# A change to a kernel

A Trainium2 kernel in raw Bass. Each change is traced through the code before it is run; then its result is given, and at the end why.

## The inputs

The reference program's inputs, by name, type and shape:

~~~text
L0_attn_a_x: float32 [8, 512, 128]
L0_attn_a_Wq: float32 [128, 128]
L0_attn_a_Wk: float32 [128, 32]
L0_attn_a_Wv: float32 [128, 32]
L0_attn_a_Wo: float32 [128, 128]
L0_attn_b_w_qkv: float32 [128, 3072]
L0_attn_b_w_out: float32 [1024, 128]
L0_attn_b_ln_g: float32 [128]
L0_attn_b_ln_b: float32 [128]
L0_attn_b_mem_beta: float32 [1, 16, 1, 1]
L0_ffn_gate_w: float32 [128, 8]
L0_ffn_gate_b: float32 [8]
L0_ffn_w1: float32 [8, 128, 512]
L0_ffn_b1: float32 [8, 512]
L0_ffn_w2: float32 [8, 512, 128]
L0_ffn_b2: float32 [8, 128]
L1_attn_a_W_in: float32 [128, 128]
L1_attn_a_b_in: float32 [128]
L1_attn_a_B_mat: float32 [128, 16]
L1_attn_a_C_mat: float32 [16, 128]
L1_attn_a_W_B: float32 [128, 128]
L1_attn_a_b_B: float32 [128]
L1_attn_a_W_D: float32 [128, 128]
L1_attn_a_b_D: float32 [128]
L1_attn_a_W_out: float32 [128, 128]
L1_attn_a_b_out: float32 [128]
L1_attn_a_W_ig: float32 [128, 16]
L1_attn_a_b_ig: float32 [16]
L1_attn_a_W_fg: float32 [128, 16]
L1_attn_a_b_fg: float32 [16]
L1_attn_a_gamma: float32 [128]
L1_attn_a_beta: float32 [128]
L1_attn_b_time_decay: float32 [128]
L1_attn_b_time_first: float32 [128]
L1_attn_b_time_mix_k: float32 [1, 1, 128]
L1_attn_b_time_mix_v: float32 [1, 1, 128]
L1_attn_b_time_mix_r: float32 [1, 1, 128]
L1_attn_b_W_key: float32 [128, 128]
L1_attn_b_W_value: float32 [128, 128]
L1_attn_b_W_receptance: float32 [128, 128]
L1_attn_b_W_output: float32 [128, 128]
L1_ffn_w_gate: int32 [384, 128]
L1_ffn_w_up: int32 [384, 128]
L1_ffn_w_down: int32 [128, 384]
~~~

## The kernel

This version passes the check below. Parts that the changes do not touch are left out, as marked.

~~~python
from contextlib import ExitStack
import math
import numpy as np
import concourse.bass as bass
from concourse import mybir
P = 128
B, T = 8, 512
N = B * T
F32, BF16 = mybir.dt.float32, mybir.dt.bfloat16
I32 = mybir.dt.int32
ALU, ACT, AX = mybir.AluOpType, mybir.ActivationFunctionType, mybir.AxisListType
HID = 384
HC = HID // P
FREE = 2
ONE = 1
def start_counters(sp, counters, freed=None, count=0):
# ... lines 17 to 20 left out
def batch(b):
    return bass.ds(b * T, T) if not isinstance(b, int) else slice(b * T, b * T + T)
def pair_of(p):
    return slice(2 * p * T, 2 * p * T + 2 * T)
PAIRS = B // 2
def read_results(sp, s, batches):
    for b in batches:
        sp.dma_start(s.rs[:, batch(b)].rearrange("p (n f) -> p n f", n=4),
                     s.moe_out[SPARE + b * T:SPARE + b * T + T, :].rearrange("(n p) f -> p n f", p=P)).then_inc(s.read_back[b], 16)
def turn_arrived(pe, s, b, count, bank):
    pe.wait_ge(s.read_back[b], count)
    for n in range(4):
        i = 4 * b + n
        mm = pe.transpose(bank[:, n * P:(n + 1) * P], s.rs[:, i * P:(i + 1) * P], s.ident)
    return mm
def norm_pe(pe, s, done, between=None, before_last=None, arrive=None):
    first = done // 2
    def centers(p):
        if arrive:
            arrive(p)
        if p > 1:
            pe.wait_ge(s.normed, ONE + done + 2 * (p - 1))
        for u in range(2):
            mm = pe.matmul(s.bank(2 * (p % 2) + u), s.cent[:, :], s.x[:, batch(2 * p + u)], start=True, stop=True)
        mm.then_inc(s.cent_ready, 1)
    def variances(p):
        pe.wait_ge(s.squared, ONE + first + p + 1)
        if p > 1:
            pe.wait_ge(s.logged, ONE + first + p - 1)
        for u in range(2):
            mm = pe.matmul(s.bank(4 + 2 * (p % 2) + u), s.avg[:, :], s.rs[:, batch(2 * p + u)], start=True, stop=True)
        mm.then_inc(s.var_ready, 1)
    centers(0)
    centers(1)
    variances(0)
    variances(1)
    centers(2)
    centers(3)
    if between:
        between()
    variances(2)
    if before_last:
        before_last()
    variances(3)
    pe.wait_ge(s.normed, ONE + done + B)
EPS = 1e-5
def norm_act(act, s, done, between=None, twice=False):
    first = done // 2
    scale, bias = (1.0 + EPS, s.eps[:, 1:2]) if twice else (1.0, s.eps[:, 0:1])
    act.preload_act_table_set("natural_log_exp_and_others")
    def squares(p):
        act.wait_ge(s.cent_ready, ONE + first + p + 1)
        act.activation(s.rs[:, pair_of(p)], s.psum[:, 2 * (p % 2):2 * (p % 2) + 2, :].rearrange("p u t -> p (u t)"),
                       ACT.Square).then_inc(s.squared, 1)
    def roots(p):
        act.wait_ge(s.var_ready, ONE + first + p + 1)
        act.activation(s.rs[:, pair_of(p)], s.psum[:, 4 + 2 * (p % 2):6 + 2 * (p % 2), :].rearrange("p u t -> p (u t)"),
                       ACT.Ln, bias=bias, scale=scale).then_inc(s.logged, 1)
        act.wait_ge(s.logged, ONE + first + p + 1)
        act.activation(s.rs[:, pair_of(p)], s.rs[:, pair_of(p)], ACT.Exp, scale=-0.5).then_inc(s.rstd_ready, 1)
    squares(0)
    squares(1)
    roots(0)
    roots(1)
    squares(2)
    squares(3)
    if between:
        between()
    roots(2)
    roots(3)
def norm_dve(dve, s, done, between=None, arrive=None):
    first = done // 2
    if arrive:
        arrive(0)
        arrive(1)
    for p in range(PAIRS):
        if p == 2 and between:
            between()
        dve.wait_ge(s.rstd_ready, ONE + first + p + 1)
        dve.tensor_tensor(s.xn[:, pair_of(p)], s.psum[:, 2 * (p % 2):2 * (p % 2) + 2, :].rearrange("p u t -> p (u t)"),
                          s.rs[:, pair_of(p)], ALU.mult).then_inc(s.normed, 2)
        if arrive and p + 2 < PAIRS:
            arrive(p + 2)
def tail_layer(nc, s, ctx, done, tag):
# ... lines 105 to 111 left out
    centered, squared, var_ready, logged, rstd_ready, normed = (
# ... lines 113 to 115 left out
    arrived, result_added = sem("arrived"), sem("result_added")
    consts, folded, fold_kept, zeroed = sem("consts"), sem("folded"), sem("fold_kept"), sem("zeroed")
# ... lines 118 to 134 left out
    S = 16
# ... lines 136 to 138 left out
    xn = {SSM: f32(T), FFN1: f32(T), RWKV: xn_row[:, 1:T + 1], FFN2: f32(T)}
# ... lines 140 to 212 left out
    if s.last:
        @block.sync
        def _(sp):
            read_results(sp, s, range(2, B))
            for b in range(B):
                sp.wait_ge(added[FFN2], ONE + b + 1)
                sp.dma_start(s.out[:, batch(b)], s.x[:, batch(b)]).then_inc(s.stored, 16)
            sp.wait_ge(s.stored, 16 * B)
    @block.tensor
    def _(pe):
# ... lines 223 to 227 left out
        def fold():
            pe.wait_ge(consts, ONE + 4)
# ... lines 230 to 234 left out
            last = take("fold", 2)
# ... lines 236 to 241 left out
            pe.matmul(last[:, P + 2:P + 3], s.cent, s.b_out, start=False, stop=True).then_inc(folded, 1)
        def center(layer, b):
# ... lines 244 to 246 left out
            else:
                pe.wait_ge(result_added, ONE + b + 1)
            pe.matmul(take("center", layer, b), s.cent, s.x[:, batch(b)], start=True, stop=True).then_inc(centered[layer], 1)
        def arrive(b):
            turn_arrived(pe, s, b, 32, take("arrived", b)).then_inc(arrived, 1)
        def variance(layer, b):
            bank = take("variance", layer, b)
            pe.wait_ge(squared[layer], ONE + b + 1)
            pe.matmul(bank, s.avg, r[layer], start=True, stop=True).then_inc(var_ready[layer], 1)
        def gates(b):
            bank = take("gates", b)
            pe.wait_ge(fold_kept, ONE + 7)
            pe.wait_ge(normed[SSM], ONE + b + 1)
            pe.matmul(bank, gates_f, xn[SSM], start=True, stop=True).then_inc(gates_ready, 1)
# ... lines 261 to 270 left out
        def variance2(b):
            bank = take("variance2", b)
            pe.wait_ge(squared2, ONE + b + 1)
            pe.matmul(bank, s.avg, r2, start=True, stop=True).then_inc(var2_ready, 1)
        def gates_and_ups(layer, b, parts=range(HC)):
            pe.wait_ge(normed[layer], ONE + b + 1)
# ... lines 277 to 336 left out
    def _(pool):
        def add_beta(b):
            pool.wait_ge(centered[SSM], ONE + b + 1)
            pool.tensor_tensor(s.x[:, batch(b)], s.x[:, batch(b)], s.beta.to_broadcast([P, T]), ALU.add).then_inc(beta_added, 1)
# ... lines 341 to 356 left out
    def _(act):
        def square(layer, b):
            act.wait_ge(centered[layer], ONE + b + 1)
            act.wait_ge(normed[layer], ONE + b)
            act.activation(r[layer], bank_of("center", layer, b), ACT.Square).then_inc(squared[layer], 1)
        def roots(layer, b):
            act.wait_ge(var_ready[layer], ONE + b + 1)
            act.activation(r[layer], bank_of("variance", layer, b), ACT.Ln, bias=s.eps[:, 0:1]).then_inc(logged[layer], 1)
            act.wait_ge(logged[layer], ONE + b + 1)
            act.activation(r[layer], r[layer], ACT.Exp, scale=-0.5).then_inc(rstd_ready[layer], 1)
        def keep_gates(b):
# ... lines 368 to 370 left out
            act.activation(ig, bank[0:S, :], ACT.Tanh, bias=half_b[0], scale=0.5).then_inc(gates_kept, 1)
            act.activation(fg, bank[32:32 + S, :], ACT.Tanh, bias=half_b[1], scale=0.5).then_inc(gates_kept, 1)
            act.activation(bx, bank[64:64 + S, :], ACT.Identity, bias=half_b[2], scale=0.5).then_inc(bx_kept, 1)
# ... lines 374 to 382 left out
        def keep_recept(b):
            act.wait_ge(recept_ready, ONE + b + 1)
            act.wait_ge(num_ready, ONE + b)
            act.activation(rec, bank_of("recept", b), ACT.Tanh, scale=0.5).then_inc(r_kept, 1)
        def tanh(b):
            act.wait_ge(pre_ready, ONE + b + 1)
            act.wait_ge(post_ready, ONE + b)
            act.activation(th, bank_of("pre", b), ACT.Tanh, bias=b_Df).then_inc(tanhed, 1)
        def weights(b):
            act.wait_ge(exponents, ONE + 3 * b + 3)
            act.wait_ge(before_ready, ONE + b + 1)
            act.activation(E, E, ACT.Exp).then_inc(exped, 1)
        def square2(b):
            act.wait_ge(post_ready, ONE + b + 1)
            act.wait_ge(scaled, ONE + b)
            act.activation(r2, bank_of("post", b), ACT.Square, bias=b_yc).then_inc(squared2, 1)
        def roots2(b):
            act.wait_ge(var2_ready, ONE + b + 1)
            act.activation(r2, bank_of("variance2", b), ACT.Ln, bias=s.eps[:, 0:1]).then_inc(logged2, 1)
            act.wait_ge(logged2, ONE + b + 1)
            act.activation(r2, r2, ACT.Exp, scale=-0.5).then_inc(rstd2_ready, 1)
        def invert(b):
            act.wait_ge(den_ready, ONE + b + 1)
            act.activation(den, den, ACT.Ln).then_inc(den_log, 1)
            act.wait_ge(den_log, ONE + b + 1)
            act.activation(den, den, ACT.Exp, scale=-1.0).then_inc(inv_ready, 1)
        act.preload_act_table_set("natural_log_exp_and_others")
        act.activation(w_pos, s.time_decay, ACT.Exp).then_inc(consts, 1)
        for rnd in range(ROUNDS):
# ... lines 412 to 416 left out
            for layer in (SSM, RWKV, FFN1, FFN2):
                if on[layer]:
                    roots(layer, b[layer])
            if live(rnd, OUT):
                invert(rnd - OUT)
            act.preload_act_table_set("silu_and_others")
# ... lines 423 to 438 left out
            act.preload_act_table_set("natural_log_exp_and_others")
# ... lines 440 to 444 left out
    def _(dve):
        def fold():
# ... lines 447 to 455 left out
            dve.tensor_copy(gates_w[:, 0:S], s.W_ig).then_inc(consts, 1)
            dve.tensor_copy(gates_w[:, 32:32 + S], s.W_fg).then_inc(consts, 1)
            dve.tensor_copy(bx_w[:, 64:64 + S], s.B_mat).then_inc(consts, 1)
            dve.wait_ge(consts, ONE + 4)
# ... lines 460 to 466 left out
            last = bank_of("fold", 2)
            dve.tensor_copy(gates_f, last[:, 0:P]).then_inc(fold_kept, 1)
            dve.tensor_tensor(b_Df, last[:, P + 1:P + 2], s.b_D, ALU.add).then_inc(fold_kept, 1)
            dve.tensor_copy(b_yc, last[:, P + 2:P + 3]).then_inc(fold_kept, 1)
            dve.scalar_tensor_tensor(gates_b, last[:, P:P + 1], 0.0, s.b_gates, ALU.add, ALU.add).then_inc(fold_kept, 1)
            dve.wait_ge(fold_kept, ONE + 6)
            for n in range(3):
                last = dve.tensor_scalar(half_b[n], gates_b[32 * n:32 * n + S, :], 0.5, None, ALU.mult)
            last.then_inc(fold_kept, 1)
        def product(layer, b):
            dve.wait_ge(rstd_ready[layer], ONE + b + 1)
# ... lines 478 to 483 left out
            dve.tensor_tensor(xn[layer], bank_of("center", layer, b), r[layer], ALU.mult).then_inc(normed[layer], 1)
        def difference(b):
            dve.wait_ge(normed[RWKV], ONE + b + 1)
            dve.wait_ge(zeroed, ONE + 6)
            dve.tensor_tensor(delta, xn[RWKV], before_x, ALU.subtract).then_inc(delta_ready, 1)
# ... lines 489 to 545 left out
        def add_arrived(b):
            dve.wait_ge(arrived, ONE + b + 1)
            dve.tensor_tensor(s.x[:, batch(b)], s.x[:, batch(b)], bank_of("arrived", b), ALU.add).then_inc(result_added, 1)
        def add_wkv(b):
            dve.wait_ge(wkv_out, ONE + b + 1)
            dve.tensor_tensor(s.x[:, batch(b)], s.x[:, batch(b)], bank_of("wkv_out", b), ALU.add).then_inc(added[RWKV], 1)
        def add_down(layer, b):
            dve.wait_ge(down_ready[layer], ONE + b + 1)
            dve.tensor_tensor(s.x[:, batch(b)], s.x[:, batch(b)], bank_of("down", layer, b), ALU.add).then_inc(added[layer], 1)
        def add_ssm(b):
# ... lines 556 to 559 left out
            dve.scalar_tensor_tensor(s.x[:, batch(b)], t_ssm, s.gamma, s.x[:, batch(b)], ALU.mult, ALU.add).then_inc(added[SSM], 1)
# ... lines 561 to 602 left out
        dve.wait_ge(added[FFN2], ONE + B)
HEADS, KV, HD = 16, 4, 8
# ... lines 605 to 607 left out
def gqa_layer(nc, s, ctx, done, tag):
# ... lines 609 to 651 left out
    QUADS, LAG = B * KV, 13
# ... lines 653 to 655 left out
    for Q in range(QUADS):
        last = Q == QUADS - 1
# ... lines 658 to 665 left out
        if Q % KV == KV - 1:
            placed[8 * Q + (26 if last else 36)] = "back", Q // KV
            placed[8 * Q + (28 if last else 44)] = "out", Q // KV
    assert len(placed) == 2 * QUADS + QUADS - 1 + B - 1 + 3 * B
    misc_use = placed.get
    use = {}
# ... lines 672 to 685 left out
    slot = {name: n for n, name in enumerate(order)}
# ... lines 687 to 691 left out
    def _(sp):
        sp.dma_start(table, s.gqa_tables).then_inc(tables, 16)
        s.load_rest(sp)
        start_counters(sp, s.next_counters, s.freed, done // B)
# ... lines 696 to 751 left out
    def _(pe):
        def first_operands():
            pe.wait_ge(tables, ONE + 16)
            pe.wait_ge(s.normed, ONE + done + 4)
            pe.matmul(misc, Wk, s.xn[:, batch(0)], start=True, stop=True).then_inc(misc_ready, 1)
            pe.matmul(pv, Wq[:, 0, :], s.xn[:, batch(0)], start=True, stop=True).then_inc(misc_ready, 1)
        def first_kept():
            pe.wait_ge(misc_read, ONE + 2)
        norm_pe(pe, s, done, first_operands, first_kept, arrive=lambda p: pe.wait_ge(s.x_loaded[p], 16))
# ... lines 761 to 797 left out
        def misc_work(name, n):
            pe.wait_ge(misc_read, ONE + use[name, n])
            if name == "keys":
                mm = pe.matmul(misc, Wk, s.xn[:, batch(n)], start=True, stop=True)
            elif name == "queries":
                mm = pe.matmul(misc, Wq[:, n % KV, :], s.xn[:, batch(n // KV)], start=True, stop=True)
# ... lines 804 to 808 left out
            elif name == "values":
                for a in range(TILES):
                    mm = pe.matmul(misc[:, 32 * a:32 * a + 32], s.xn[:, n * T + a * P:n * T + (a + 1) * P], s.Wv,
# ... lines 812 to 824 left out
        pe.wait_ge(s.normed, ONE + done + B)
# ... lines 826 to 837 left out
    def _(act):
        def keep_keys(b):
# ... lines 840 to 843 left out
            act.activation(k_high_part, misc, ACT.Copy, scale=k_high).then_inc(k_kept, 1)
            act.wait_ge(k_kept, ONE + 2 * b + 2)
            act.sem_inc(misc_read, 1)
        def keep_queries(Q, bank=misc):
# ... lines 848 to 850 left out
            act.activation(q_raw, bank, ACT.Identity, bias=slopes[:, Q % KV:Q % KV + 1],
                           scale=HD ** -0.5).then_inc(q_kept, 1)
            act.activation(q_high_part, bank, ACT.Copy, scale=q_high).then_inc(q_kept, 1)
            act.wait_ge(q_kept, ONE + 2 * Q + 2)
            act.sem_inc(misc_read, 1)
        def weights(n):
# ... lines 857 to 859 left out
            act.activation(E[:, kt % 2, r, :], bank_of("exp", n), ACT.Exp).then_inc(exped, 1)
# ... lines 861 to 874 left out
        norm_act(act, s, done, first_operands)
# ... lines 876 to 890 left out
    def _(dve):
# ... lines 892 to 911 left out
        norm_dve(dve, s, done, first_keys)
# ... lines 913 to 947 left out
        def add_out(b):
            dve.wait_ge(misc_ready, ONE + use["out", b] + 1)
            dve.tensor_tensor(s.x[:, batch(b)], s.x[:, batch(b)], misc, ALU.add).then_inc(x_added, 1)
# ... lines 951 to 975 left out
def infini_layer(nc, s, ctx, done, tag):
# ... lines 977 to 980 left out
    restart_set, arrived, result_added = sem("restart_set"), sem("arrived"), sem("result_added")
    consts, beta_ready, beta_math, affine = sem("consts"), sem("beta_ready"), sem("beta_math"), sem("affine")
# ... lines 983 to 1004 left out
    UT, US, UNITS, QT = 256, 8, 2 * B, 128
# ... lines 1006 to 1009 left out
    D = f32(2 * 512).rearrange("p (i s n) -> p i s n", i=2, s=2)
# ... lines 1011 to 1030 left out
    sm = s.rs[:, 0:2 * T].rearrange("p (j n) -> p j n", j=2)
    o = s.rs[:, 2 * T:4 * T].rearrange("p (s i n) -> p s i n", s=2, i=2)
    oT = s.rs[:, 4 * T:8 * T].rearrange("p (c t) -> p c t", c=CH)
# ... lines 1034 to 1038 left out
    xa_of = lambda u: streams(s.xn[:, :], u)
    seg_of = lambda u, t: s.xn[:, (t // 4 * 4 + u // 4) * T + u % 4 * QT + t % 4 * SEG:][:, 0:SEG]
    KEY, QUERY = 0, 1
    tok = lambda t: slice(t * SEG, (t + 1) * SEG)
    part = lambda g: slice(32 * g, 32 * g + 32)
    half = lambda e: slice(64 * e, 64 * e + 64)
# ... lines 1045 to 1050 stand in the diff
        return ONE + u // 4 * per_pair + n
    def chunk(u, c):
        return 2 * (u % 4) + c
    LAST = 7
    def moves(u, c):
# ... lines 1056 to 1071 left out
    place = {use: n for n, use in enumerate(turns)}
    turn_bank = lambda *use: s.bank(TURNS[place[use] % 2])
# ... lines 1074 to 1081 left out
        if what == "densities":
            return den_turned, cnt(u, 1, 1)
        return x_added, cnt(u, 1, 1)
    yield counters
# ... lines 1086 to 1092 stand in the diff
                m = chunk(u, c)
                if m == LAST:
                    continue
                sp.wait_ge(state_ready, cntp(u, 7, m))
                for i in range(1 + c):
                    sp.wait_ge(d_ready, cnt(u, 4, 2 * c + i + 1))
                    for st in range(2):
                        for g in range(G):
                            sp.dma_start(dch[64 * st + 32 * i:64 * st + 32 * i + 32, 256 * g:256 * g + 256],
# ... lines 1102 to 1116 stand in the diff
                mm = pe.matmul(s.psum[:, PR + n % 2, UT * k:UT * k + UT], w_of(KEY if n % 2 else QUERY, n // 2 * 2 + k),
                               xa_of(u), start=True, stop=True)
            mm.then_inc(projected, 1)
        def take(*use):
# ... lines 1121 to 1129 left out
        def scores(u, j, free):
            pe.wait_ge(roped, cnt(u, 8, 4 * j + 4))
            pe.wait_ge(*free)
            for t in range(US):
                for g in range(G):
                    p, k = 2 * j + g // 2, g % 2
                    mm = pe.matmul(s.psum[part(g), PQ + j, 64 * t:64 * t + 64], tq[:, p, k, tok(t)],
                                   kb[:, p % 2, US * k + t, :, :], start=True, stop=True)
            mm.then_inc(scored, 1)
# ... lines 1139 to 1148 left out
        def gram(u, c, free):
            pe.wait_ge(*free)
            for st in range(2):
                t = 4 * st + 2 * c
                for j in range(2):
                    for g in range(G):
                        for e in range(2):
                            a = 128 * st + 64 * j
                            mm = pe.matmul(s.psum[part(g), PQ + e, a:a + 64].rearrange("p (z k) -> p z k", z=2),
# ... lines 1158 to 1160 left out
        def recall(bank, u, c, z):
            for st in range(2):
                for i in range(2):
                    for j in range(2):
                        for g in range(G):
                            a = 256 * i + 128 * j
                            mm = pe.matmul(s.psum[part(g), bank + st, a:a + P],
# ... lines 1168 to 1171 left out
        def recall_keys(u, c):
            pe.wait_ge(state_kept, cntp(u, 7, chunk(u, c)))
            pe.wait_ge(d_ready, cnt(u, 4, 2 * c))
            recall(KB, u, c, KEY).then_inc(recalled, 1)
        def inner(bank, u, c, z, fresh):
            for st in range(2):
                for j in range(2):
                    for e in range(2):
                        for g in range(G):
                            a = 256 + 128 * j + 64 * e
                            mm = pe.matmul(s.psum[part(g), bank + st, a:a + ID], GR[part(g), c, e, st, j, z, :],
# ... lines 1183 to 1185 left out
        def inner_keys(u, c):
            pe.wait_ge(gram_kept, cnt(u, 2, c + 1))
            pe.wait_ge(d_ready, cnt(u, 4, 2 * c + 1))
            inner(KB, u, c, KEY, chunk(u, c) == 0).then_inc(inner_ready, 1)
        def recall_queries(u, c, free):
            pe.wait_ge(*free)
            if chunk(u, c):
                pe.wait_ge(state_kept, cntp(u, 7, chunk(u, c)))
                recall(PQ, u, c, QUERY)
        def inner_queries(u, c):
            pe.wait_ge(turned, cnt(u, 2, 2))
            pe.wait_ge(v_kept, cnt(u, 4, 4))
            for st in range(2):
                for i in range(2):
                    t = 4 * st + 2 * c + i
                    for j in range(2):
                        for e in range(2):
                            for g in range(G):
                                a = 256 * i + 128 * j + 64 * e
                                pe.matmul(s.psum[part(g), PQ + st, a:a + ID], PT[part(g), j, t, e, :],
# ... lines 1206 to 1210 left out
            inner(PQ, u, c, QUERY, False).then_inc(q_ready, 1)
# ... lines 1212 to 1216 left out
        def update_state(u, c):
# ... lines 1218 to 1222 left out
            for k in range(CH):
                for e in range(2):
                    for st in range(2):
                        j, g = k // G, k % G
                        a = 256 * g + (2 * j + e) * ID
                        mm = pe.matmul(s.psum[half(e), KB + st, ID * k:ID * k + ID],
# ... lines 1229 to 1239 left out
        def out_projected(u):
            pe.wait_ge(ot_kept, cnt(u, 4, 4))
            bank = take("projected", u)
            for k in range(CH):
# ... lines 1244 to 1261 stand in the diff
            gram(u, 1, (gram_kept, cnt(u, 2, 1)))
            project(u + 1, 2)
            values(u + 1, 0)
            if m:
# ... lines 1266 to 1268 left out
            project(u + 1, 3)
# ... lines 1270 to 1273 left out
            project(u + 1, 4)
            inner_queries(u, 0)
            project(u + 1, 5)
# ... lines 1277 to 1279 left out
            project(u + 1, 6)
            scores(u + 1, 0, (o_kept, cnt(u, 2, 1)))
            out_turned(u, 0, 1)
            recall_keys(u, 1)
            project(u + 1, 7)
            values(u + 1, 2)
            inner_keys(u, 1)
            if u + 2 < UNITS:
                project(u + 2, 0)
# ... lines 1289 to 1291 left out
            if u + 2 < UNITS:
                project(u + 2, 1)
# ... lines 1294 to 1296 left out
            scores(u + 1, 1, (o_kept, cnt(u, 2, 2)))
# ... lines 1298 to 1300 left out
        def closing_step(u):
# ... lines 1302 to 1313 left out
            out_turned(u, 0, 1)
            recall_keys(u, 1)
            recall_queries(u, 1, (o_kept, cnt(u, 2, 1)))
            inner_keys(u, 1)
            inner_queries(u, 1)
# ... lines 1319 to 1324 stand in the diff
        closing_step(UNITS - 1)
    @block.scalar
# ... lines 1327 to 1333 stand in the diff
                           scale=-1.0).then_inc(relued, 1)
            act.wait_ge(relued, cnt(u, 8, n + 1))
            act.activation(ebuf[:, n % 2, :, :], ebuf[:, n % 2, :, :], ACT.Exp, scale=-1.0).then_inc(exped, 1)
        def values_kept(u, n):
# ... lines 1338 to 1342 left out
        def grams_kept(u, c):
            act.wait_ge(gram_ready, cnt(u, 2, c + 1))
            act.wait_ge(q_ready, cnt(u, 2, 0))
            act.activation(GR[:, c, :, :, :, :, :].rearrange("p e s j z k -> p e (s j z k)"), s.psum[:, PQ:PQ + 2, 0:256],
# ... lines 1347 to 1360 left out
        def second_half_placed(u):
            act.wait_ge(d_ready, cnt(u, 4, 2))
            act.wait_ge(state_ready, cntp(u, 7, chunk(u, 0)))
            for st in range(2):
                for g in range(G):
                    last = act.activation(dch[64 * st + 32:64 * st + 64, 256 * g:256 * g + 256], D[part(g), 1, st, :], ACT.Copy)
            last.then_inc(d_placed, 1)
# ... lines 1368 to 1376 stand in the diff
            exponent(0, 6)
            exponent(0, 7)
            softmax_exp(0, 0)
            exponent(1, 0)
            exponent(1, 1)
        def step(u):
# ... lines 1383 to 1385 left out
            exponent(u + 1, 2)
# ... lines 1387 to 1390 left out
            exponent(u + 1, 3)
            keys_kept(u, 1, 0)
            keys_kept(u, 1, 1)
            exponent(u + 1, 4)
            second_half_placed(u)
            exponent(u + 1, 5)
            values_kept(u + 1, 1)
            out_kept(u, 0, 0)
            exponent(u + 1, 6)
            out_kept(u, 0, 1)
            exponent(u + 1, 7)
            values_kept(u + 1, 2)
            if u + 2 < UNITS:
                exponent(u + 2, 0)
            values_kept(u + 1, 3)
            softmax_exp(u + 1, 0)
            if u + 2 < UNITS:
                exponent(u + 2, 1)
            out_kept(u, 1, 0)
            out_kept(u, 1, 1)
        def closing_step(u):
# ... lines 1412 to 1415 left out
                for st in range(2):
                    keys_kept(u, n, st)
            second_half_placed(u)
            out_kept(u, 0, 0)
# ... lines 1420 to 1425 stand in the diff
        closing_step(UNITS - 1)
    @block.gpsimd
    def _(pool):
        pool.sem_inc(s.freed, 1)
        def rope(u, n):
# ... lines 1431 to 1439 left out
            else:
                if p > 1:
                    pool.wait_ge(scored, cnt(u, 2, 1))
                for e in range(2):
                    last = pool.tensor_tensor(kb[half(e), p % 2, :, e, :],
                                              ktmp[half(e), p % 2, :, :].rearrange("p c (t k) -> p (c t) k", k=SEG),
                                              rot[half(e), 1, :, :].rearrange("p c (t k) -> p (c t) k", k=SEG), ALU.add)
                last.then_inc(roped, 1)
# ... lines 1448 to 1456 left out
        pool.memset(zexp, 0.0).then_inc(consts, 1)
        pool.memset(kb, 0.0).then_inc(consts, 1)
        pool.memset(state, 0.0).then_inc(consts, 1)
        pool.wait_ge(consts, ONE + 4)
# ... lines 1461 to 1480 left out
    def _(dve):
        dve.memset(restart, 1.0).then_inc(restart_set, 1)
        dve.wait_ge(restart_set, ONE + 1)
        dve.memset(restart[:, :, 0], 0.0).then_inc(consts, 1)
        dve.wait_ge(beta_ready, ONE + 2)
        dve.tensor_scalar(betas[:, 0, :], betas[:, 0, :], 1e-20, None, ALU.max).then_inc(beta_math, 1)
        dve.wait_ge(beta_math, ONE + 1)
        dve.reciprocal(betas[:, 2, :], betas[:, 0, :]).then_inc(beta_math, 1)
# ... lines 1489 to 1503 stand in the diff
            p = n // 2
            cos = s.rope_cos[:, QT * (u % 4):QT * (u % 4) + QT].unsqueeze(1).to_broadcast([P, 4, QT])
            both = lambda a: a.rearrange("p c (s t) -> p (c s) t", s=2)
            dve.wait_ge(relued, cnt(u, 8, n + 1))
            if n == 0:
                dve.wait_ge(scored, cnt(u, 2, 0))
            dve.wait_ge(roped, max(ONE, cnt(u, 8, n - 1)))
            dve.tensor_tensor(both(ktmp[:, p % 2, :, :] if n % 2 else tq[:, p, :, :]), both(pair), cos, ALU.mult).then_inc(cos_ready, 1)
            dve.stream_shuffle(rot[:, n % 2, :, :].rearrange("p c t -> p (c t)"), s.bank(PR + n % 2), SWAP).then_inc(rot_ready, 1)
            if n == 0 and u > 1:
                dve.wait_ge(q_ready, cnt(u - 1, 2, 0))
            dve.wait_ge(exped, cnt(u, 8, n + 1))
            dve.scalar_tensor_tensor(skq[:, u % 2, KEY if n % 2 else QUERY, 2 * p:2 * p + 2, :], pair, 0.0, ebuf[:, n % 2, :, :],
                                     ALU.max, ALU.add).then_inc(elu_ready, 1)
# ... lines 1518 to 1549 left out
        def row_maxima(u, j):
            dve.wait_ge(scored, cnt(u, 2, j + 1))
            dve.scalar_tensor_tensor(grid(sm[:, j, :]), grid(s.bank(PQ + j)), ID ** -0.5,
# ... lines 1553 to 1568 left out
        def chain(u, c, i):
# ... lines 1570 to 1584 left out
            dve.tensor_tensor(heads(D[:, i, :, :]), heads(s.psum[:, KB:KB + 2, 256 * i:256 * i + 256]),
# ... lines 1586 to 1589 left out
        def states_added(u, c):
# ... lines 1591 to 1593 left out
            for e in range(2):
                old = state[half(e), :, :, 64 * e:64 * e + 64]
                change = s.psum[half(e), KB:KB + 2, :].rearrange("p s (c n) -> p s c n", c=CH)
                if m:
                    last = dve.tensor_tensor(old, old, change, ALU.add)
                else:
                    last = dve.tensor_copy(old, change)
            last.then_inc(state_kept, 1)
        def out_weighed(u, c):
# ... lines 1603 to 1606 left out
            dve.tensor_tensor(heads(o.rearrange("p s i n -> p s (i n)")), heads(s.psum[:, PQ:PQ + 2, :]),
                              aq[:, u % 2, :, :].rearrange("p (s t) q -> p s t q", s=2)[:, :, 2 * c:2 * c + 2, :]
                              .rearrange("p s t q -> p s (t q)").unsqueeze(3).to_broadcast([P, 2, US, ID]),
                              ALU.mult).then_inc(o_kept, 1)
        def add_out(u):
# ... lines 1612 to 1618 stand in the diff
            row_maxima(0, 0)
            take_projection(0, 6)
# ... lines 1621 to 1626 stand in the diff
            take_projection(u + 1, 0)
            if u:
                add_out(u - 1)
            row_weights(u, 0)
            take_projection(u + 1, 1)
# ... lines 1632 to 1636 left out
            take_projection(u + 1, 2)
            chain(u, 0, 1)
            take_projection(u + 1, 3)
            sum_keys(u + 1, 1)
            take_projection(u + 1, 4)
            out_weighed(u, 0)
            take_projection(u + 1, 5)
# ... lines 1644 to 1647 left out
            take_projection(u + 1, 6)
            chain(u, 1, 1)
            take_projection(u + 1, 7)
# ... lines 1651 to 1657 left out
        def closing_step(u):
# ... lines 1659 to 1664 left out
            chain(u, 0, 1)
            out_weighed(u, 0)
            states_added(u, 0)
            chain(u, 1, 0)
# ... lines 1669 to 1674 stand in the diff
        closing_step(UNITS - 1)
        dve.wait_ge(x_added, ONE + UNITS)
E, MC = 8, 4
B1, B2 = 2 * MC * P, 2 * MC * P + MC
# ... lines 1679 to 1687 left out
def moe_layer(nc, s, ctx, done, tag):
# ... lines 1689 to 1705 left out
    TP = TOK // PAIRS
# ... lines 1707 to 1731 left out
    moe_in = s.moe_in[done // B // 2]
# ... lines 1733 to 1735 left out
    both = lambda a: a.rearrange("p u t -> p (u t)")
    cent_banks = lambda p: s.psum[:, 2:4, :] if p in (1, 2) else s.psum[:, 0:2, :]
    var_banks = s.psum[:, 4:6, :]
# ... lines 1739 to 1745 left out
    first_pair = done // 2
    @block.sync
    def _(sp):
        sp.dma_start(experts, s.expert_w).then_inc(weights_in, 16)
        start_counters(sp, s.next_counters, s.freed, done // B)
# ... lines 1751 to 1759 left out
        with sp.Fori(0, TILES_MOE // 2) as pair:
            t = pair * 2
            rows_next = [row_of(t + (u + 2)) for u in range(2)]
            for u in range(2):
                sp.wait_ge(ids_kept, ONE + pair + 1)
# ... lines 1765 to 1771 stand in the diff
            if p == 2:
                pe.wait_ge(s.normed, ONE + done + 4)
            if p == 3:
                pe.wait_ge(tokens_scaled, ONE + 2)
            for u in range(2):
                mm = pe.matmul(cent_banks(p)[:, u, :], s.cent[:, :], s.x[:, batch(2 * p + u)], start=True, stop=True)
            mm.then_inc(s.cent_ready, 1)
        def variances(p):
            pe.wait_ge(s.squared, ONE + first_pair + p + 1)
            if p:
                pe.wait_ge(s.logged, ONE + first_pair + p)
            for u in range(2):
                mm = pe.matmul(var_banks[:, u, :], s.avg[:, :], s.rs[:, batch(2 * p + u)], start=True, stop=True)
            mm.then_inc(s.var_ready, 1)
        def gates(p):
            pe.wait_ge(s.normed, ONE + done + 2 * p + 2)
            if p > 1:
                pe.wait_ge(rows_ready, ONE + p - 1)
            for n in range(TP):
                i = p * TP + n
                mm = pe.matmul(logits(p)[:, n, :], s.xn[:, i * P:(i + 1) * P], s.gate_w, start=True, stop=True)
            mm.then_inc(logits_ready, 1)
        def tokens(p):
            if p == 2:
                pe.wait_ge(s.logged, ONE + first_pair + PAIRS)
            else:
                pe.wait_ge(s.normed, ONE + done + (2, 6, 0, 8)[p])
            for b in (2 * p, 2 * p + 1):
                for n in range(4):
                    i = 4 * b + n
                    mm = pe.transpose(token_bank(b)[:, n * P:(n + 1) * P], s.xn[:, i * P:(i + 1) * P], s.ident)
# ... lines 1803 to 1808 left out
        centers(0)
        centers(1)
        variances(0)
        variances(1)
        gates(0)
        tokens(0)
        centers(2)
        gates(1)
        variances(2)
        pe.wait_ge(constants, ONE + 2)
        ranks(0)
        centers(3)
        variances(3)
# ... lines 1822 to 1829 left out
        pe.wait_ge(tokens_scaled, ONE + B)
# ... lines 1831 to 1837 left out
        with pe.Fori(0, TILES_MOE // 2) as pair:
            t = pair * 2
# ... lines 1840 to 1847 left out
            for u in range(2):
                pe.wait_ge(loaded[u], ONE + pair * 16 + 32)
# ... lines 1850 to 1860 left out
    def _(pool):
        pool.sem_inc(s.freed, 1)
        pool.wait_ge(s.zero_rows, 2 * 16 * ZERO_DMAS)
        for p in range(PAIRS):
# ... lines 1865 to 1871 left out
        with pool.Fori(0, TILES_MOE // 2) as pair:
            t = pair * 2
            pool.wait_ge(ids_ready, ONE + pair + 1)
# ... lines 1875 to 1880 left out
            for u in range(2):
                pool.wait_ge(stored[u], pair * 32 + 32)
                pool.sem_inc(out_free, 1)
    @block.scalar
    def _(act):
        act.preload_act_table_set("natural_log_exp_and_others")
        def squares(p):
            act.wait_ge(s.cent_ready, ONE + first_pair + p + 1)
            act.activation(s.rs[:, pair_of(p)], both(cent_banks(p)), ACT.Square).then_inc(s.squared, 1)
        def roots(p):
            act.wait_ge(s.var_ready, ONE + first_pair + p + 1)
            act.activation(s.rs[:, pair_of(p)], both(var_banks), ACT.Ln, bias=s.eps[:, 0:1]).then_inc(s.logged, 1)
            act.wait_ge(s.logged, ONE + first_pair + p + 1)
            act.activation(s.rs[:, pair_of(p)], s.rs[:, pair_of(p)], ACT.Exp, scale=-0.5).then_inc(s.rstd_ready, 1)
        def exponentials(p):
            act.wait_ge(step, ONE + p * ROUTE + 3)
            act.activation(t0, t0, ACT.Exp).then_inc(exped, 1)
        squares(0)
        squares(1)
        roots(0)
        roots(1)
        squares(2)
        exponentials(0)
        roots(2)
        squares(3)
        exponentials(1)
        roots(3)
        exponentials(2)
        exponentials(3)
        with act.Fori(0, TILES_MOE // 2) as pair:
            t = pair * 2
            for u in range(2):
                act.wait_ge(down_ready, ONE + t)
                act.wait_ge(up_ready, ONE + t * MC + (u * MC + 2))
                for c in range(2):
                    act.activation(h[:, u, c, :], s.bank(2 + 2 * u)[:, c * R:(c + 1) * R], ACT.Relu,
                                   bias=own[:, u, B1 + c:B1 + c + 1]).then_inc(h_act, 1)
    @block.vector
    def _(dve):
# ... lines 1920 to 1928 left out
        def product(p):
            dve.wait_ge(s.rstd_ready, ONE + first_pair + p + 1)
            dve.tensor_tensor(s.xn[:, pair_of(p)], both(cent_banks(p)), s.rs[:, pair_of(p)], ALU.mult).then_inc(s.normed, 2)
# ... lines 1932 to 2009 left out
        for p in range(PAIRS):
# ... lines 2011 to 2017 left out
        n = PAIRS * ROUTE
# ... lines 2019 to 2057 left out
        with dve.Fori(0, TILES_MOE // 2) as pair:
            t = pair * 2
# ... lines 2060 to 2069 left out
            dve.wait_ge(ids_kept, ONE + pair + 1)
            dve.wait_ge(out_free, ONE + t)
            dve.tensor_tensor(ids_i, ids, s.spare_rows.rearrange("p (n m) -> p n m", n=2), ALU.max).then_inc(ids_ready, 1)
            dve.wait_ge(ids_ready, ONE + pair + 1)
# ... lines 2074 to 2087 left out
WEIGHTS, WEIGHT_COLS = _columns(
    [("avg", P), ("cent", P), ("ident", P)]
    + [("w_qkv", 3 * CH * P), ("w_out", CH * P), ("ln_g", 1), ("ln_b", 1), ("mem_beta", 4)]
# ... lines 2091 to 2102 left out
def build(nc, x_in, weights, ints, gqa_tables, expert_w, out, layers):
    with ExitStack() as ctx:
        def sb(name, shape, dt=F32):
            return ctx.enter_context(nc.sbuf_tensor(name, shape, dt))
        def sem(name):
            return ctx.enter_context(nc.semaphore("norm_" + name))
# ... lines 2109 to 2113 left out
        s.avg, s.cent, s.ident = weight("avg"), weight("cent"), weight("ident")
        s.w_qkv, s.w_out, s.ln_g, s.ln_b = weight("w_qkv"), weight("w_out"), weight("ln_g"), weight("ln_b")
# ... lines 2116 to 2125 left out
        s.low_first, s.high_first, s.before, s.ramp = weight("low_first"), weight("high_first"), weight("before"), weight("ramp")
# ... lines 2127 to 2129 left out
        s.xn = sb("xn", [P, N])
        s.rs = sb("rs", [P, N])
        s.sq = sb("sq", [P, 2, T])
        s.eps = sb("eps", [P, 2])
# ... lines 2134 to 2136 left out
        s.psum = ctx.enter_context(nc.psum_tensor("psum", [P, 8, T], F32))
        s.bank = lambda i: s.psum[:, i, :]
        s.cent_ready, s.squared = sem("cent_ready"), sem("squared")
        s.var_ready, s.logged, s.rstd_ready = sem("var_ready"), sem("logged"), sem("rstd_ready")
        s.normed = sem("normed")
        norm_counters = (s.cent_ready, s.squared, s.var_ready, s.logged, s.rstd_ready, s.normed)
# ... lines 2143 to 2148 left out
        consts = ctx.enter_context(nc.semaphore("consts"))
        s.stored = ctx.enter_context(nc.semaphore("stored"))
        s.freed = ctx.enter_context(nc.semaphore("freed"))
        s.x_loaded = [ctx.enter_context(nc.semaphore(f"x_loaded{p}")) for p in range(PAIRS)]
        s.read_back = [ctx.enter_context(nc.semaphore(f"read_back{b}")) for b in range(B)]
        bodies, scopes = [], []
        for n, kind in enumerate(layers):
            scopes.append(ExitStack())
            bodies.append(LAYERS[kind](nc, s, scopes[n], n * B, f"l{n}"))
        counters = next(bodies[0])
        with nc.Block() as block:
            @block.sync
            def _(sp):
                sp.dma_start(w[:, 0:2 * P], weights[:, 0:2 * P]).then_inc(s.loaded, 16)
                for p in range(PAIRS):
# ... lines 2164 to 2168 left out
            def _(dve):
                dve.memset(s.eps[:, 0:1], EPS).then_inc(consts, 1)
                dve.memset(s.eps[:, 1:2], EPS * EPS).then_inc(consts, 1)
                dve.wait_ge(consts, 2)
# ... lines 2173 to 2186 left out
        def dequantise(dve):
            dve.tensor_scalar(wf[:, :], wi, float(np.float32(1.0 / 127.0)), None, ALU.mult).then_inc(consts, 1)
            dve.wait_ge(consts, 3)
        s.load_rest, s.clear_rows, s.rest_there, s.dequantise = load_rest, clear_rows, rest_there, dequantise
        s.out = out
# ... lines 2192 to 2197 stand in the diff
            nc.clear_and_free_semaphores(counters)
            counters = s.next_counters
        nc.all_engine_barrier()
LAYERS = {"tail": tail_layer, "gqa": gqa_layer, "infini": infini_layer,
# ... lines 2202 to 2234 left out
def lay_out(i):
    f = lambda name: np.asarray(i[name])
    x = np.ascontiguousarray(f("L0_attn_a_x").reshape(N, P).T)
    avg = np.full((P, P), 1.0 / P, np.float32)
    col = lambda a: np.concatenate([a.reshape(-1, 1), np.zeros((P - a.size, 1), a.dtype)])
    rows = lambda a: np.concatenate([a, np.zeros((P - a.shape[0], a.shape[1]), a.dtype)])
    parts = {"avg": avg, "cent": np.eye(P, dtype=np.float32) - avg, "ident": np.eye(P, dtype=np.float32)}
    parts["w_qkv"] = f("L0_attn_b_w_qkv")
    parts["w_out"] = f("L0_attn_b_w_out").reshape(CH, P, P).transpose(1, 0, 2).reshape(P, CH * P)
    parts["ln_g"], parts["ln_b"] = col(f("L0_attn_b_ln_g")), col(f("L0_attn_b_ln_b"))
# ... lines 2245 to 2284 left out
MODEL = ["gqa", "moe", "infini", "moe", "tail"]
def kernel(**inputs):
# ... lines 2287 to 2295 left out
    return np.ascontiguousarray(results[0]["out"].T).reshape(B, T, P)
~~~

## The check

Each version is built for the chip and then run in the instruction-level simulator with its race detector on. The run must end, and the outputs must be finite and agree with the reference within bounds. A version can fail by a data race, a semaphore race, a deadlock, NaN or inf, wrong values, a read of memory that it has not written, or a refusal by the build. The simulator fills memory that was never written with NaN and refuses most reads of bytes that still belong to an earlier tile. The race detector takes semaphore waits and drains, with what follows from them, as order. Queue order serves between TensorE's matmuls and transposes, except in the row-tile case below; on another engine it does not order a compute instruction's write after an earlier compute instruction's read, whatever the distance. It also counts as data races, when nothing orders them, two engines on one PSUM bank and 32-partition quadrant, reads included; two matmuls from different row tiles of one tiling mode into one bank and quadrant; and two Pool instructions in which different Q7 cores both read or both write the same 16 partitions, the cores being counted from each operand's start partition. A wait on an engine's compute instruction covers its earlier compute instructions. Most reads of SBUF or PSUM bytes last written under another tensor's name are refused, padding included.

## Change 1, to the kernel above

~~~diff
--- before.py
+++ after.py
@@ -1045,6 +1045,13 @@
     quad = lambda j, e: slice((2 * j + e) * ID, (2 * j + e + 1) * ID)
     grid = lambda a: a.rearrange("p (a k) -> p a k", k=SEG)
     KB, PR, PQ, TURNS = 0, 3, 5, (2, 7)
+    first_pair = done // 2
+    pair_batches = lambda p: (p, p + B // 2)
+    pair_view = lambda a, p: a.rearrange("p (s b t) -> p b s t", s=2, b=B // 2)[:, p]
+    cent_banks = lambda p: (PQ, PQ + 1) if p % 2 else (KB, KB + 1)
+    result_banks = lambda p: (PR, PR + 1) if p % 2 else TURNS
+    var_banks = lambda p: TURNS if p == 3 else result_banks(p)
+    banks = lambda pair: s.psum[:, pair[0]:pair[1] + 1, :]
     def cnt(u, per_unit, n):
         return ONE + u * per_unit + n
     def cntp(u, per_pair, n):
@@ -1086,7 +1093,7 @@
     block = ctx.enter_context(nc.Block(no_gpsimd_drain=True))
     @block.sync
     def _(sp):
-        read_results(sp, s, range(2, B))
+        read_results(sp, s, (1, 5, 2, 6, 3, 7))
         start_counters(sp, s.next_counters, s.freed, done // B)
         for u in range(UNITS):
             for c in range(2):
@@ -1102,15 +1109,42 @@
                                          D[part(g), i, st, :]).then_inc(moved, 16)
     @block.tensor
     def _(pe):
-        def arrive(p):
-            if p > 1:
-                pe.wait_ge(s.logged, ONE + done // 2 + p - 1)
-            for u in range(2):
-                turn_arrived(pe, s, 2 * p + u, 16, s.bank(4 + 2 * (p % 2) + u)).then_inc(arrived, 1)
+        def turn_results(p):
+            for b, bank in zip(pair_batches(p), result_banks(p)):
+                turn_arrived(pe, s, b, 16, s.bank(bank)).then_inc(arrived, 1)
+        def centers(p):
             pe.wait_ge(result_added, ONE + 2 * p + 2)
-        norm_pe(pe, s, done, arrive=arrive)
-        pe.wait_ge(affine, ONE + B)
-        pe.wait_ge(consts, ONE + 4)
+            for b, bank in zip(pair_batches(p), cent_banks(p)):
+                mm = pe.matmul(s.bank(bank), s.cent[:, :], s.x[:, batch(b)], start=True, stop=True)
+            mm.then_inc(s.cent_ready, 1)
+        def variances(p):
+            pe.wait_ge(s.squared, ONE + first_pair + p + 1)
+            for b, bank in zip(pair_batches(p), var_banks(p)):
+                mm = pe.matmul(s.bank(bank), s.avg[:, :], s.rs[:, batch(b)], start=True, stop=True)
+            mm.then_inc(s.var_ready, 1)
+        def norm():
+            turn_results(0)
+            centers(0)
+            turn_results(1)
+            centers(1)
+            variances(0)
+            variances(1)
+            pe.wait_ge(s.logged, ONE + first_pair + 1)
+            turn_results(2)
+            pe.wait_ge(s.logged, ONE + first_pair + 2)
+            turn_results(3)
+            pe.wait_ge(s.normed, ONE + done + 2)
+            centers(2)
+            pe.wait_ge(s.normed, ONE + done + 4)
+            centers(3)
+            variances(2)
+            pe.wait_ge(affine, ONE + 2)
+            project(0, 0)
+            pe.wait_ge(s.logged, ONE + first_pair + 3)
+            variances(3)
+            project(0, 1)
+            pe.wait_ge(s.logged, ONE + first_pair + PAIRS)
+            pe.wait_ge(consts, ONE + 4)
         def project(u, n):
             pe.wait_ge(elu_ready, max(ONE, cnt(u, 8, n - 1)))
             for k in range(2):
@@ -1244,18 +1278,17 @@
                 mm = pe.matmul(bank[:, 0:UT], s.w_out[:, k * P:(k + 1) * P], oT[:, k, :], start=k == 0, stop=k == CH - 1)
             mm.then_inc(out_ready, 1)
         def opening_step():
-            project(0, 0)
-            project(0, 1)
             for n in range(4):
                 project(0, n + 2)
                 values(0, n)
-            scores(0, 0, (affine, ONE))
+            scores(0, 0, (s.normed, ONE + done + B))
             project(0, 6)
             project(0, 7)
             project(1, 0)
             project(1, 1)
             densities(0)
-            scores(0, 1, (affine, ONE))
+            scores(0, 1, (s.normed, ONE + done + B))
+            pe.wait_ge(affine, ONE + B)
         def step(u):
             m = chunk(u, 0)
             gram(u, 0, (masked, cnt(u, 2, 2)))
@@ -1319,6 +1352,7 @@
             out_turned(u, 1, 0)
             out_turned(u, 1, 1)
             out_projected(u)
+        norm()
         opening_step()
         for u in range(UNITS - 1):
             step(u)
@@ -1327,7 +1361,17 @@
     def _(act):
         act.activation(betas[:, 0, :], s.mem_beta, ACT.Sigmoid).then_inc(beta_ready, 1)
         act.activation(betas[:, 1, :], s.mem_beta, ACT.Sigmoid, scale=-1.0).then_inc(beta_ready, 1)
-        norm_act(act, s, done, twice=True)
+        act.preload_act_table_set("natural_log_exp_and_others")
+        def squares(p):
+            act.wait_ge(s.cent_ready, ONE + first_pair + p + 1)
+            act.activation(pair_view(s.rs, p), banks(cent_banks(p)), ACT.Square).then_inc(s.squared, 1)
+        def roots(p):
+            act.wait_ge(s.var_ready, ONE + first_pair + p + 1)
+            for b, bank in zip(pair_batches(p), var_banks(p)):
+                last = act.activation(s.rs[:, batch(b)], s.bank(bank), ACT.Ln, bias=s.eps[:, 1:2], scale=1.0 + EPS)
+            last.then_inc(s.logged, 1)
+            act.wait_ge(s.logged, ONE + first_pair + p + 1)
+            act.activation(pair_view(s.rs, p), pair_view(s.rs, p), ACT.Exp, scale=-0.5).then_inc(s.rstd_ready, 1)
         def exponent(u, n):
             act.wait_ge(projected, cnt(u, 8, n + 1))
             act.activation(ebuf[:, n % 2, :, :], s.bank(PR + n % 2).rearrange("p (c t) -> p c t", c=2), ACT.Relu,
@@ -1368,9 +1412,18 @@
         def softmax_exp(u, j):
             act.wait_ge(shifted, cnt(u, 2, j + 1))
             act.activation(sm[:, j, :], sm[:, j, :], ACT.Exp).then_inc(sm_exp, 1)
+        def norm():
+            squares(0)
+            squares(1)
+            roots(0)
+            roots(1)
+            squares(2)
+            squares(3)
+            roots(2)
+            exponent(0, 0)
+            roots(3)
+            exponent(0, 1)
         def opening_step():
-            exponent(0, 0)
-            exponent(0, 1)
             for n in range(4):
                 exponent(0, n + 2)
                 values_kept(0, n)
@@ -1420,6 +1473,7 @@
             out_kept(u, 0, 1)
             out_kept(u, 1, 0)
             out_kept(u, 1, 1)
+        norm()
         opening_step()
         for u in range(UNITS - 1):
             step(u)
@@ -1489,15 +1543,30 @@
         dve.wait_ge(beta_math, ONE + 2)
         dve.tensor_tensor(betas[:, 3, :], betas[:, 2, :], betas[:, 1, :], ALU.mult).then_inc(beta_math, 1)
         dve.wait_ge(beta_math, ONE + 3)
-        def arrive(p):
-            for b in (2 * p, 2 * p + 1):
-                dve.wait_ge(arrived, ONE + b + 1)
-                dve.tensor_tensor(s.x[:, batch(b)], s.x[:, batch(b)], s.bank(4 + b % 4), ALU.add).then_inc(result_added, 1)
-        norm_dve(dve, s, done, arrive=arrive)
-        for b in range(B):
-            dve.wait_ge(s.normed, ONE + done + b + 1)
-            dve.tensor_scalar(s.xn[:, batch(b)], s.xn[:, batch(b)], s.ln_g, s.ln_b, ALU.mult, ALU.add).then_inc(affine, 1)
-        dve.wait_ge(consts, ONE + 4)
+        def add_results(p):
+            for n, (b, bank) in enumerate(zip(pair_batches(p), result_banks(p))):
+                dve.wait_ge(arrived, ONE + 2 * p + n + 1)
+                dve.tensor_tensor(s.x[:, batch(b)], s.x[:, batch(b)], s.bank(bank), ALU.add).then_inc(result_added, 1)
+        def norm_pair(p):
+            dve.wait_ge(s.rstd_ready, ONE + first_pair + p + 1)
+            dve.tensor_tensor(pair_view(s.xn, p), banks(cent_banks(p)), pair_view(s.rs, p), ALU.mult).then_inc(s.normed, 2)
+        def scale_pair(p):
+            dve.wait_ge(s.normed, ONE + done + 2 * p + 2)
+            for b in pair_batches(p):
+                dve.tensor_scalar(s.xn[:, batch(b)], s.xn[:, batch(b)], s.ln_g, s.ln_b, ALU.mult, ALU.add).then_inc(affine, 1)
+        def norm():
+            add_results(0)
+            add_results(1)
+            norm_pair(0)
+            add_results(2)
+            norm_pair(1)
+            add_results(3)
+            scale_pair(0)
+            scale_pair(1)
+            norm_pair(2)
+            take_projection(0, 0)
+            norm_pair(3)
+            dve.wait_ge(consts, ONE + 4)
         every = lambda q: q.unsqueeze(1).to_broadcast([P, US, 4])
         def take_projection(u, n):
             pair = s.bank(PR + n % 2).rearrange("p (c t) -> p c t", c=2)
@@ -1612,7 +1681,7 @@
             dve.wait_ge(out_ready, cnt(u, 1, 1))
             dve.tensor_tensor(x_of(u), x_of(u), turn_bank("projected", u)[:, 0:UT].rearrange("p (s t) -> p s t", s=2), ALU.add).then_inc(x_added, 1)
         def opening_step():
-            for n in range(6):
+            for n in range(1, 6):
                 take_projection(0, n)
                 if n % 2:
                     sum_keys(0, n // 2)
@@ -1621,6 +1690,8 @@
             take_projection(0, 7)
             sum_keys(0, 3)
             place_z(0)
+            scale_pair(2)
+            scale_pair(3)
             density_math(0)
             row_maxima(0, 1)
         def step(u):
@@ -1669,6 +1740,7 @@
             chain(u, 1, 1)
             out_weighed(u, 1)
             add_out(u)
+        norm()
         opening_step()
         for u in range(UNITS - 1):
             step(u)
@@ -1765,7 +1837,7 @@
                 load(rows_next[u], u)
         for u in range(2):
             sp.wait_ge(stored[u], TILES_MOE // 2 * 32)
-        read_results(sp, s, range(2))
+        read_results(sp, s, s.first_read)
     @block.tensor
     def _(pe):
         def centers(p):
@@ -2192,6 +2264,7 @@
         for n, body in enumerate(bodies):
             s.last = n == len(layers) - 1
             s.next_counters = [] if s.last else next(bodies[n + 1])
+            s.first_read = (0, B // 2) if layers[n + 1:n + 2] == ["infini"] else (0, 1)
             with scopes[n]:
                 for _ in body:
                     pass
~~~

### Trace

1. The hunks, in the diff's order:
   - Helpers: `pair_batches(p)`=(p,p+4); `pair_view`; `cent_banks` 0,1 even and 5,6 odd; `result_banks` 2,7 even and 3,4 odd; `var_banks` 2,7 / 3,4 / 2,7 / 2,7.
   - SP: `read_results` order becomes 1,5,2,6,3,7.
   - PE: `norm_pe` and its `arrive` are replaced by `norm`, which includes `project(0,0)` and `project(0,1)`. The `affine` B wait moves to the end of `opening_step`, and `scores(0,*)` waits `normed` B.
   - ACT: own `squares`/`roots`, with `exponent(0,0)` and `(0,1)` moved into `norm`.
   - DVE: `add_results`, `norm_pair`, `scale_pair`, `norm`. `take_projection(0,0)` moves in, and `scale_pair(2)`, `(3)` move into `opening_step`.
   - moe SP: `read_results(sp, s, s.first_read)`.
   - build: `s.first_read` is (0,4) before infini, else (0,1).

2. Shapes. `pair_view` splits N=4096 as s=2, b=4, t=512; `[:, p]` leaves [128,2,512] at columns 512p and 2048+512p, which are batches p and p+4. `banks((0,1))` is `s.psum[:, 0:2, :]`, the same shape and order as `zip(pair_batches, cent_banks)`. `banks` is never given (2,7), which would span six banks; `roots` uses one `s.bank(bank)` per batch instead. Rearranging a tensor directly is an ordinary view. All operands of `norm_pair` match.

3. Does each batch get read back? Moe at n=1 sets `first_read` from `layers[2:3] == ["infini"]`. With MODEL a list this is true, giving 0 and 4; infini adds 1,5,2,6,3,7, so every `read_back[b]` gets 16 and `turn_arrived(..., 16, ...)` is met. Were `layers` a tuple, batch 4 would never arrive; the call is left out, and the printed MODEL is a list. The attribute is set before the body runs. Moe at n=3 gives 0,1, and tail's `range(2, B)` brings all to 32.

4. Moe now writes `s.rs` batch 4 instead of batch 1. It does so after both `stored[u]` waits at `TILES_MOE // 2 * 32`, when all output stores have landed. The moe scratch allocations are left out; nothing printed shows a late user of rs columns 2048 to 2559.

5. First trips on PE. `turn_results(0)` writes banks 2,7 and `arrived` reaches 2. `add_results(0)` waits 1 then 2, and `result_added` reaches 2. `centers(0)` waits 2 and writes 0,1. `turn_results(1)` writes 3,4, and DVE waits 3 and 4. `centers(1)` waits 4 and writes 5,6. `variances(0)` overwrites 2,7: their DVE reads ended at `result_added` 2. `variances(1)` overwrites 3,4, closed by the wait for 4.

6. Middle trip. `logged` 1 means both Ln reads of 2,7 are done, since the increment sits on the second and a wait covers earlier ones; then `turn_results(2)` writes 2,7. `logged` 2 frees 3,4 for `turn_results(3)`. `centers(2)` waits `normed` 2 (reader of 0,1 finished, and `rstd_ready` puts `squares(0)` before it) and `result_added` 6. `centers(3)` waits `normed` 4 and `result_added` 8. `variances(2)` writes 2,7, whose DVE read was covered by 6.

7. Last trips. `project(0,0)` writes bank 3. The last reader was `add_results(3)`, covered by 8. `variances(3)` goes to 2,7 after `logged` 3. `project(0,1)` writes bank 4, also covered by 8. `logged` 4 then guards 2,7 before the turn banks come into use.

8. Can the three queues circle?
   - ACT runs sq0, sq1, ro0, ro1, sq2, sq3, ro2, exponent(0,0), ro3, exponent(0,1).
   - DVE runs add0, add1, n0, add2, n1, add3, sc0, sc1, n2, take(0,0), n3.
   - n0 needs ro0, which needs `variances(0)`. add2 needs `logged` 1 only; n1 needs ro1; add3 needs `logged` 2.
   - `centers(2)` and `(3)` need n0, n1, add3. `project(0,0)` needs sc0, all before n2 on DVE.
   - ACT's exponent(0,0) needs `projected` 1, and PE reaches it without ro3. PE's `variances(3)` needs `logged` 3, which ACT gives before exponent(0,0).
   - take(0,0) needs `relued` and `exped` 1, and n3 needs ro3, which needs no DVE work after add3.
   - No cycle.

9. Which xn does unit 0 read? `seg_of` picks batch `t // 4 * 4 + u // 4`: 0 and 4 for u=0..3. That is pair 0, and `affine` 2 comes after both operations of `scale_pair(0)`. `project(1,0)` and `values(0,n)` use the same pair. Pair 1 begins at u=4 and pairs 2,3 at u=8 and 12. PE waits `affine` 8 at the end of opening. After place_z in the DVE order, scale 2 and scale 3 need only `normed` 6 and 8 from DVE itself, so that wait is met.

10. Aliases: `sm` is rs columns 0 to 1023, `o` the next 1024, `oT` the rest. `norm_pair(3)` and earlier read rs on DVE; does `row_maxima(0,0)` writing `sm` race with them? DVE order would not be enough, but it waits `scored` 1, and `scores(0,0)` waited `(s.normed, ONE + done + B)`. The same wait frees banks 5,6, read by `norm_pair(3)`, and 0,1, read by `norm_pair(2)`.

11. Before that wait PE issues `project(0,2..6)` and `values(0,n)`. Projections stay on 3,4 behind `elu_ready`. The bank of `values` is in left-out lines; the layout leaves the turn banks 2,7 for it, guarded by `logged` 4. No printed line puts it on 0,1 or 5,6.

12. rs on the other side: `squares(p)` overwrites the transposed results. Its `cent_ready` follows `result_added`, which follows `arrived`, so transposes and their DMA are finished. Ln overwrites squares after `var_ready`, when PE has read them; Exp waits `logged`. The remaining SP reads land in batches that nothing touches before `read_back[b]`.

13. Moved `consts` waits. Counter 4 covers restart, zexp, kb, state. `project(0,0)` reads weights and xn; `take_projection(0,0)` writes tq, rot, skq from the bank and ebuf. None is a constant of that set. DVE takes n=0 in `norm`, then `range(1, 6)`, so `sum_keys(0,0)` at n=1 still follows both takes. Its `scored` and `roped` waits are at ONE. Pool rope follows its own memsets, and DVE's `consts` increment was early.

14. Totals: `normed` 4×2=8, `squared`, `logged`, `rstd_ready`, `cent_ready` and `var_ready` 4 each, `affine` 8, `arrived` 8. These equal the former totals, so later layers' `done` bases hold. Apart from the `ONE` that SP adds in `start_counters`, each counter has one incrementing engine. `bias=s.eps[:, 1:2], scale=1.0 + EPS` retains the `twice=True` arithmetic, and the table preload is kept.

15. Weighing: no fault follows from the printed lines. The riskiest new access is `sm` and banks 5,6 reused while the last pairs are still normalised, closed by `scores(0, 0, (s.normed, ONE + done + B))`. The residue lies in the hidden bank of `values` and hidden scratch aliases. The forecast is a pass.

Verdict before the run: it passes the check (chance of passing: 82 in 100).

### Result

The version passed the check. It also gave the right result on a Trainium2 chip.

## Why change 1 passed

A near version failed with a data race:

~~~text
PsumBankConflict: PSUM bank conflict (core 0): PE WRITE(psum) and the earlier DVE READ(psum) both use PSUM bank 2, partitions 0-31, and nothing orders them: the earlier instruction is DVE instruction #967 and engine PE is only synchronized with DVE instructions through #965.
Prior Instruction I-24281 : DVE TensorTensor wait:S[l2_arrived]>=6 out=[dt.float32@x_set+1024:[[4096, 128], [1, 512]]] in=[dt.float32@x_set+1024:[[4096, 128], [1, 512]], dt.float32@psum_set+1024:[[4096, 128], [1, 512]]] op=AluOpType.add  update:S[l2_result_added]++1
[cut]
~~~

From that version to this one:

~~~diff
--- before.py
+++ after.py
@@ -1050,6 +1050,7 @@
     pair_view = lambda a, p: a.rearrange("p (s b t) -> p b s t", s=2, b=B // 2)[:, p]
     cent_banks = lambda p: (PQ, PQ + 1) if p % 2 else (KB, KB + 1)
-    var_banks = lambda p: (PR, PR + 1) if p == 1 else TURNS
-    banks = lambda pair: s.psum[:, pair[0]:pair[1] + 1:pair[1] - pair[0], :]
+    result_banks = lambda p: (PR, PR + 1) if p % 2 else TURNS
+    var_banks = lambda p: TURNS if p == 3 else result_banks(p)
+    banks = lambda pair: s.psum[:, pair[0]:pair[1] + 1, :]
     def cnt(u, per_unit, n):
         return ONE + u * per_unit + n
@@ -1110,5 +1111,5 @@
     def _(pe):
         def turn_results(p):
-            for b, bank in zip(pair_batches(p), var_banks(p)):
+            for b, bank in zip(pair_batches(p), result_banks(p)):
                 turn_arrived(pe, s, b, 16, s.bank(bank)).then_inc(arrived, 1)
         def centers(p):
@@ -1367,5 +1368,7 @@
         def roots(p):
             act.wait_ge(s.var_ready, ONE + first_pair + p + 1)
-            act.activation(pair_view(s.rs, p), banks(var_banks(p)), ACT.Ln, bias=s.eps[:, 1:2], scale=1.0 + EPS).then_inc(s.logged, 1)
+            for b, bank in zip(pair_batches(p), var_banks(p)):
+                last = act.activation(s.rs[:, batch(b)], s.bank(bank), ACT.Ln, bias=s.eps[:, 1:2], scale=1.0 + EPS)
+            last.then_inc(s.logged, 1)
             act.wait_ge(s.logged, ONE + first_pair + p + 1)
             act.activation(pair_view(s.rs, p), pair_view(s.rs, p), ACT.Exp, scale=-0.5).then_inc(s.rstd_ready, 1)
@@ -1542,5 +1545,5 @@
         dve.wait_ge(beta_math, ONE + 3)
         def add_results(p):
-            for n, (b, bank) in enumerate(zip(pair_batches(p), var_banks(p))):
+            for n, (b, bank) in enumerate(zip(pair_batches(p), result_banks(p))):
                 dve.wait_ge(arrived, ONE + 2 * p + n + 1)
                 dve.tensor_tensor(s.x[:, batch(b)], s.x[:, batch(b)], s.bank(bank), ALU.add).then_inc(result_added, 1)
~~~

The place easiest to break is the bank into which PE turns the last results. Before `turn_results(3)`, PE waits only for `logged` 2. That count says nothing about `add_results(2)`, which may still be reading 2 and 7. The line that keeps it right is `result_banks = lambda p: (PR, PR + 1) if p % 2 else TURNS`: pair 3 goes to 3 and 4. Their earlier DVE reads ended at `result_added` 4, awaited in `centers(1)`, and their Ln reads at `logged` 2.

The near version took result banks from `var_banks`, which sent pair 3 to `TURNS` as well. The message names the DVE read: with `ONE` equal to 1, `l2_arrived` >= 6 is p=2, n=0, and `psum_set+1024` is bank 2. The PE write is not named; it is likely the first transpose of `turn_results(3)`. PE first waits for `result_added` 6 in `centers(2)`, after that write.

The deciding rule is in the message, and the Trainium skill's PSUM page agrees: two engines on one bank and quadrant need a semaphore between them. The variances of pair 3 may still use 2 and 7, because by then `result_added` 8 and `logged` 3 have been awaited.

The trace in hindsight. The forecast was right. Steps 5 to 7 decided it: together they cover the DVE and ACT readers of 2, 7, 3 and 4 at every reuse. Step 11 is false in "Before that wait PE issues `project(0,2..6)`": the loop issues n + 2 for n = 0 to 3, so 2 to 5, and `project(0, 6)` follows `scores(0, 0, ...)`. Step 8 is false in "which needs no DVE work after add3": ro3 needs `variances(3)`, which PE issues after `project(0, 0)` and its wait for `affine` 2, so it needs `scale_pair(0)`, which follows add3 on DVE; that work comes before n3 and needs only `normed` 2, so there is still no cycle. Steps 4 and 11 rested on left-out lines, the moe scratch allocations and the bank of `values`; the pass shows no fault there in the simulator, and the chip gave the right result.

To carry over. When a reordered schedule reuses PSUM banks across several roles, list for each write the last reader on every other engine and the wait that covers it; a wait on ACT's read of a bank does not cover a later DVE read of the same bank.
